# A change to a kernel

A Trainium2 kernel in Tile for eight cores. Each change is traced through the code before it is run; then its result is given, and at the end why.

## The inputs

From the reference program:

~~~python
kernel_name = 'mk_adj_resnorm_d4_adj_128_ca932c'
~~~

The reference program's inputs, by name, type and shape, before any split over the cores:

~~~text
x: bfloat16 [3327, 128]
adj: bfloat16 [3327, 3327]
L0_gnn_W: bfloat16 [128, 128]
L0_gnn_b: bfloat16 [128]
L1_gnn_Wq: bfloat16 [1024, 128]
L1_gnn_Wk: bfloat16 [1024, 128]
L1_gnn_Wv: bfloat16 [1024, 128]
L1_gnn_Wo: bfloat16 [128, 1024]
L2_gnn_W: bfloat16 [128, 128]
L2_gnn_b: bfloat16 [128]
L3_gnn_weight: bfloat16 [128, 128]
L3_gnn_att_src: bfloat16 [1, 128]
L3_gnn_att_dst: bfloat16 [1, 128]
~~~

## The kernel

This version passes the check below.

~~~python
import concourse.bass as bass
from concourse import mybir
from concourse.kernels.custom_comms.mesh import tile_mesh_allgather_device
from concourse.expressions import smin, smax
from concourse.masks import make_identity
F32 = mybir.dt.float32
BF = mybir.dt.bfloat16
AF = mybir.ActivationFunctionType
OP = mybir.AluOpType
AX = mybir.AxisListType
ET = mybir.EngineType
N = 3327
D = 128
NR = 416
PR = 104
Q = 4
T = 26
NB = 16
TOK = N * 8
GROUPS = [list(range(8))]
FLAT = 480000
SCALE = D ** -0.5
def input_shard_spec():
    return {}
def kernel(tc, ins, outs):
    nc = tc.nc
    x_d, adj_d = ins["x"], ins["adj"]
    out_d = outs[0]
    pid = nc.sync.partition_id()
    last = pid // 7
    start = nc.sync.snap(smin(pid * NR, N - NR))
    def dram(name, shape, dt=BF):
        return nc.dram_tensor(name, shape, dt)
    h0g = dram("h0g", [(8 * NR + 1) * D])
    eg = dram("eg", [8, 128, T * NR])
    flat = [dram(nm, [FLAT]) for nm in ("qf", "kf", "vf", "of")]
    yb, yg = dram("yb", [2 * D], F32), dram("yg", [9 * 2 * D], F32)
    h2g = dram("h2g", [(8 * NR + 1) * D])
    DW = D + 2
    h3g = dram("h3g", [(8 * NR + 1) * DW])
    def gather(dst, src, pattern=None, stream=None):
        tile_mesh_allgather_device(tc, dst, src, pattern, replica_groups=GROUPS, stream=stream)
    def gather_rows(g, own, width):
        dst = g[0:8 * NR * width].rearrange("(r p f) -> r p f", r=8, p=PR)
        gather(dst, own.rearrange("p q f -> p (q f)"), "R p f -> S R p f")
    from contextlib import ExitStack
    with ExitStack() as top:
        const = top.enter_context(tc.tile_pool(name="const", bufs=1))
        small = top.enter_context(tc.tile_pool(name="small", bufs=2))
        identb = const.tile([128, 128], BF, name="identb")
        make_identity(nc, identb[:])
        identf = const.tile([128, 128], F32, name="identf")
        make_identity(nc, identf[:])
        nc.scalar.preload_act_table_set("natural_log_exp_and_others")
        zrow = const.tile([1, 1024], BF, name="zrow")
        nc.vector.memset(zrow[:], 0.0)
        zrowf = const.tile([1, 256], F32, name="zrowf")
        nc.vector.memset(zrowf[:], 0.0)
        adjT = const.tile([128, T, NR + 1], BF, name="adjT")
        xT0 = const.tile([PR + 1, Q, D], F32, name="xres")
        r0 = const.tile([PR + 1, Q], F32, name="r0")
        r2 = const.tile([PR + 1, Q], F32, name="r2")
        w0T = const.tile([D, D], BF, name="w0T")
        b0 = const.tile([PR + 1, D], BF, name="b0")
        w2 = const.tile([D, D], BF, name="w2")
        b2 = const.tile([PR, D], BF, name="b2")
        w3n = const.tile([D, D], BF, name="w3n")
        w3T = const.tile([D, D], BF, name="w3T")
        att = const.tile([D, 2], BF, name="att")
        watt = const.tile([D, 2], BF, name="watt")
        watb = const.tile([D, 128], BF, name="watb")
        woT = const.tile([128, 8, D], BF, name="woT")
        def row_bcast(dst, src):
            nc.scalar.dma_start(out=dst, in_=src.rearrange("(o f) -> o f", o=1).to_broadcast([PR, D]))
        def layernorm(dst, src):
            P_ = src.shape[0]
            stats = small.tile([P_, Q, 6], F32, name="stats%d" % P_)
            mv = small.tile([P_, Q, 2], F32, name="mv%d" % P_)
            rstd = small.tile([P_, Q], F32, name="rstd%d" % P_)
            epst = small.tile([P_, Q], F32, name="epst%d" % P_)
            for q in range(Q):
                nc.vector.bn_stats(stats[:, q, :], src[:, q, :])
                nc.vector.bn_aggr(mv[:, q, :], stats[:, q, :])
            nc.vector.tensor_scalar(epst[:], mv[:, :, 1], 1e-5, None, OP.add)
            nc.scalar.activation(rstd[:], epst[:], AF.Ln)
            nc.scalar.activation(rstd[:], rstd[:], AF.Exp, scale=-0.5)
            for q in range(Q):
                nc.vector.tensor_scalar(dst[:, q, :], src[:, q, :], mv[:, q, 0:1], rstd[:, q:q + 1],
                                        OP.subtract, OP.mult)
        def load_gathered(dst, g, W=D):
            gf = g[:]
            nc.sync.dma_start(out=dst[0:112], in_=gf[0:2912 * W].rearrange("(p e) -> p e", p=112).rearrange("p (t f) -> p t f", t=T))
            nc.sync.dma_start(out=dst[112:128], in_=gf[2913 * W:3329 * W].rearrange("(p e) -> p e", p=16).rearrange("p (t f) -> p t f", t=T))
        def own_rows(flat_ap):
            return flat_ap.rearrange("(p q f) -> p q f", p=PR, q=Q)
        for g, W in ((h0g, D), (h2g, D), (h3g, DW)):
            nc.gpsimd.dma_start(out=g[8 * NR * W:(8 * NR + 1) * W].rearrange("(o f) -> o f", o=1), in_=zrow[:, 0:W])
        nc.gpsimd.dma_start(out=yg[8 * 256:9 * 256].rearrange("(o f) -> o f", o=1), in_=zrowf[:])
        for f in flat[0:3]:
            nc.gpsimd.dma_start(out=f[417 * 1024:418 * 1024].rearrange("(o f) -> o f", o=1), in_=zrow[:])
        for rr in (0, 1, 416, 417):
            nc.gpsimd.dma_start(out=flat[3][rr * 1024:(rr + 1) * 1024].rearrange("(o f) -> o f", o=1), in_=zrow[:])
        pe_ = top.enter_context(tc.tile_pool(name="ebuf", bufs=2))
        E0 = pe_.tile([128, T, NR], BF, name="E")
        NX = NR + 1
        PX = PR + 1
        RQ = [PR, PR, PR, PX]
        with tc.tile_pool(name="pa", bufs=1) as pa, tc.tile_pool(name="psa", bufs=1, space=bass.MemoryType.PSUM) as psa:
            adjn = pa.tile([PX, Q, N], BF, name="adjn")
            junk = pa.tile([PX, N], BF, name="junk")
            prev = nc.sync.snap(smax(start - 1, 0))
            asrc = adj_d[bass.ds(start, NR), :].rearrange("(p q) m -> p q m", q=Q)
            xo = pa.tile([PX, Q, D], BF, name="xo")
            nc.vector.memset(xo[:], 0.0)
            w0n = pa.tile([D, D], BF, name="w0n")
            nc.scalar.dma_start(out=w0n[:], in_=ins["L0_gnn_W"][:, :])
            nc.scalar.dma_start(out=b0[:], in_=ins["L0_gnn_b"][:].rearrange("(o f) -> o f", o=1).to_broadcast([PX, D]))
            nc.sync.dma_start(out=xo[0:PR], in_=x_d[bass.ds(start, NR), :].rearrange("(p q) f -> p q f", q=Q))
            for q in range(Q - 1):
                nc.sync.dma_start(out=adjn[0:PR, q, :], in_=asrc[:, q, :])
            nc.sync.dma_start(out=adjn[PR:PX, Q - 1, :], in_=adj_d[bass.ds(prev, 1), :])
            nc.sync.dma_start(out=adjn[0:PR, Q - 1, :], in_=asrc[:, Q - 1, :])
            nc.sync.dma_start(out=xo[PR:PX, Q - 1, :], in_=x_d[bass.ds(prev, 1), :])
            wn, wT = [], []
            for nm in ("Wk", "Wq", "Wv"):
                t_ = pa.tile([128, 8, D], BF, name="n" + nm)
                nc.sync.dma_start(out=t_[:], in_=ins["L1_gnn_" + nm][:, :].rearrange("(c p) f -> p c f", p=128))
                wn.append(t_)
                wT.append(pa.tile([D, 8, 128], BF, name="t" + nm))
            won = pa.tile([D, 1024], BF, name="won")
            nc.sync.dma_start(out=won[:], in_=ins["L1_gnn_Wo"][:, :])
            nc.sync.dma_start(out=b2[:], in_=ins["L2_gnn_b"][:].rearrange("(o f) -> o f", o=1).to_broadcast([PR, D]))
            nc.sync.dma_start(out=w2[:], in_=ins["L2_gnn_W"][:, :])
            nc.sync.dma_start(out=w3n[:], in_=ins["L3_gnn_weight"][:, :])
            nc.sync.dma_start(out=att[:, 0:1], in_=ins["L3_gnn_att_src"][0:1, :].rearrange("o f -> f o"))
            nc.sync.dma_start(out=att[:, 1:2], in_=ins["L3_gnn_att_dst"][0:1, :].rearrange("o f -> f o"))
            ms = ExitStack()
            ms.enter_context(tc.manual_schedule(engines={ET.PE, ET.Activation}))
            def bank(bufs=5):
                return psa.tile([128, 512], F32, name="big", bufs=bufs)
            def trs(dst, srcs, eng):
                k, m = srcs[0].shape[0], srcs[0].shape[1]
                pt = bank()[:].bitcast(BF)
                for i, s in enumerate(srcs):
                    nc.tensor.transpose(pt[0:m, i * 128:i * 128 + k], s, identb[0:k, 0:k])
                eng(dst, pt[0:m, 0:len(srcs) * 128].rearrange("m (n k) -> m n k", k=128)[:, :, 0:k])
            trs(w0T[:].unsqueeze(1), [w0n[:]], nc.vector.tensor_copy)
            xT = pa.tile([D, Q, PX], BF, name="xTb")
            trs(xT[:], [xo[:, q, :] for q in range(Q)], nc.vector.tensor_copy)
            rs = small.tile([PX, Q], F32, name="rs")
            nc.vector.memset(rs[:], 0.0)
            for q in range(Q):
                if q % 2 == 0:
                    nc.vector.reduce_sum(rs[0:RQ[q], q:q + 1], adjn[0:RQ[q], q, :], axis=AX.X)
                else:
                    nc.scalar.activation(junk[0:RQ[q]], adjn[0:RQ[q], q, :], AF.Copy, accum_out=rs[0:RQ[q], q:q + 1])
            nc.vector.tensor_scalar(rs[:], rs[:], 1.0, None, OP.add)
            lg = small.tile([PX, Q], F32, name="lg")
            lg2 = small.tile([PX, Q], F32, name="lg2")
            msk = small.tile([PX, Q], F32, name="msk")
            rsc = small.tile([PX, Q], F32, name="rsc")
            nc.vector.tensor_scalar(rsc[:], rs[:], 1e-18, None, OP.max)
            nc.vector.tensor_scalar(msk[:], rs[:], 0.0, None, OP.is_gt)
            nc.scalar.activation(lg[:], rsc[:], AF.Ln)
            nc.scalar.activation(r0[:], lg[:], AF.Exp, scale=-0.5)
            nc.vector.tensor_tensor(r0[:], r0[:], msk[:], OP.mult)
            nc.scalar.activation(lg2[:], rs[:], AF.Ln)
            nc.scalar.activation(r2[:], lg2[:], AF.Exp, scale=-0.5)
            h0 = pa.tile([PX, Q, D], BF, name="h0")
            ph = psa.tile([PX, Q, D], F32, name="pacc", bufs=2)
            for q in range(Q):
                nc.tensor.matmul(ph[:, q, :], xT[:, q, :], w0T[:], start=True, stop=True)
            hf = pa.tile([PX, Q, D], F32, name="hf")
            nc.vector.tensor_tensor(hf[:], ph[:], b0[:].unsqueeze(1).to_broadcast([PX, Q, D]), OP.add)
            nc.vector.tensor_tensor(h0[:], hf[:], r0[:].unsqueeze(2).to_broadcast([PX, Q, D]), OP.mult)
            gather_rows(h0g, h0[0:PR], D)
            nc.gpsimd.memset(adjT[:, T - 1, :], 0.0)
            nc.gpsimd.memset(E0[:, T - 1, :], 0.0)
            for t in range(T):
                np_ = 128 if t < T - 1 else 127
                if t % 2 == 0:
                    pt = bank()[:].bitcast(BF)
                o = (t % 2) * 512
                for q in range(Q):
                    nc.tensor.transpose(pt[0:np_, o + q * PR:o + q * PR + RQ[q]],
                                        adjn[0:RQ[q], q, t:t + 26 * (np_ - 1) + 1:26], identb[0:RQ[q], 0:RQ[q]])
                if t < T - 2 and t % 2 == 1:
                    nc.vector.tensor_copy(adjT[:, t - 1:t + 1, :], pt.rearrange("p (a e) -> p a e", a=2)[:, :, 0:NX])
                elif t >= T - 2:
                    nc.vector.tensor_copy(adjT[0:np_, t, :], pt[0:np_, o:o + NX])
            for i in range(3):
                trs(wT[i][:], [wn[i][:, c, :] for c in range(8)], nc.scalar.copy)
            trs(woT[:], [won[:, c * 128:(c + 1) * 128] for c in range(8)], nc.scalar.copy)
            trs(w3T[:].unsqueeze(1), [w3n[:]], nc.vector.tensor_copy)
            for t in range(0, T - 2, 3):
                nc.scalar.activation(E0[:, t:t + 3, :], adjT[:, t:t + 3, 0:NR], AF.Exp, scale=2.0)
            nc.scalar.activation(E0[:, T - 2, :], adjT[:, T - 2, 0:NR], AF.Exp, scale=2.0)
            nc.scalar.activation(E0[0:127, T - 1, :], adjT[0:127, T - 1, 0:NR], AF.Exp, scale=2.0)
            hg = pa.tile([128, T, D], BF, name="hg")
            load_gathered(hg, h0g)
            po = psa.tile([PX, Q, D], F32, name="pacc", bufs=2)
            for q in range(Q):
                for t in range(T):
                    nc.tensor.matmul(po[0:RQ[q], q, :], adjT[:, t, q * PR:q * PR + RQ[q]], hg[:, t, :],
                                     start=(t == 0), stop=(t == T - 1))
            y = pa.tile([PX, Q, D], F32, name="y")
            x1 = pa.tile([PX, Q, D], BF, name="x1bf")
            nc.vector.memset(y[:], 0.0)
            for q in range(Q):
                R = RQ[q]
                nc.vector.tensor_tensor(y[0:R, q], po[0:R, q], h0[0:R, q], OP.add)
                nc.vector.scalar_tensor_tensor(y[0:R, q], y[0:R, q], r0[0:R, q:q + 1], xo[0:R, q], OP.mult, OP.add)
            layernorm(xT0, y)
            nc.vector.tensor_copy(x1[:], xT0[:])
            x1T = pa.tile([D, Q, PX], BF, name="x1T")
            trs(x1T[:], [x1[:, q, :] for q in range(Q)], nc.vector.tensor_copy)
            bufs3 = []
            for i, fi in enumerate((1, 0, 2)):
                buf = pa.tile([PX, Q, 1024], BF, name="qkvbuf%d" % i)
                for q in range(Q):
                    R = RQ[q]
                    for hf_ in range(2):
                        pq = bank()
                        nc.tensor.matmul(pq[0:R], x1T[:, q, 0:R], wT[i][:, 4 * hf_:4 * hf_ + 4, :], start=True, stop=True)
                        if hf_ == 0:
                            nc.vector.tensor_copy(buf[0:R, q, 0:512], pq[0:R])
                        else:
                            nc.scalar.copy(buf[0:R, q, 512:1024], pq[0:R])
                eng = nc.sync if i < 2 else nc.scalar
                eng.dma_start(out=flat[fi][0:1024].rearrange("(o f) -> o f", o=1), in_=buf[PR:PX, Q - 1, :])
                eng.dma_start(out=flat[fi][1024:417 * 1024].rearrange("(p q f) -> p q f", p=PR, q=Q), in_=buf[0:PR])
            pw = psa.tile([128, 512], F32, name="pacc", bufs=2)
            nc.tensor.matmul(pw[:, 0:2], w3n[:], att[:], start=True, stop=True)
            nc.vector.tensor_copy(watt[:], pw[:, 0:2])
            nc.vector.tensor_copy(watb[:], pw[:, 1:2].to_broadcast([128, 128]))
            ms.close()
        off = nc.sync.snap(last * 1024 + 1024 - pid * 128)
        cc = [nc.sync.snap((pid + k) % 8) for k in range(8)]
        tok0 = [nc.sync.snap(off + smin(c * (NR * 8), (N - NR) * 8)) for c in cc]
        corr = const.tile([PR, Q, D], F32, name="corr")
        att_s = ExitStack()
        pb = att_s.enter_context(tc.tile_pool(name="pb", bufs=1, reuse_waits="tile"))
        kc = pb.tile([128, NB, 208], BF, name="kc")
        vc = pb.tile([128, NB, 208], BF, name="vc")
        qc = pb.tile([PR, 8, NB, 32], BF, name="qc")
        kp = pb.tile([128, T, 4, 32], BF, name="kp")
        qps = [pb.tile([PR, Q, 4, 32], BF, name="qp%d" % i) for i in range(4)]
        pk = att_s.enter_context(tc.tile_pool(name="kq", bufs=1, reuse_waits="tile"))
        KT = pk.tile([128, 4, T, 128], BF, name="KT")
        QT = pk.tile([128, 4, 2, NR], BF, name="QT")
        V = pk.tile([128, NB, T, 9], BF, name="V")
        O = pk.tile([PR, 8, NB, Q, 8], BF, name="O")
        pw_ = att_s.enter_context(tc.tile_pool(name="pw", bufs=4, reuse_waits="tile"))
        pss = att_s.enter_context(tc.tile_pool(name="pss", bufs=1, space=bass.MemoryType.PSUM, reuse_waits="tile"))
        def batches(f, o, b0_, nb, length):
            base = f[bass.ds(o, NB * TOK)].rearrange("(b z) -> b z", z=TOK)
            return base[b0_:b0_ + nb, 0:length]
        def load_kv(dst, f, g):
            a_ = f[bass.ds(off + 4 * g * TOK, 128 * 208)].rearrange("(p e) -> p e", p=128)
            src_ = bass.AP(a_.tensor, a_.offset, [(208, 128), (TOK, 4), (1, 208)], runtime_checks=a_.runtime_checks)
            nc.sync.dma_start(out=dst[:, 4 * g:4 * g + 4, :], in_=src_)
        def load_q(k):
            nc.sync.dma_start(out=qc[:, k], in_=batches(flat[0], tok0[k], 0, NB, NR * 8).rearrange("b (p e) -> p b e", p=PR))
        load_kv(kc, flat[1], 0)
        load_q(0)
        load_kv(vc, flat[2], 0)
        for g in range(1, 4):
            load_kv(kc, flat[1], g)
            load_kv(vc, flat[2], g)
        for k in range(1, 8):
            load_q(k)
        nc.gpsimd.memset(kp[:], 0.0)
        for qp in qps:
            nc.gpsimd.memset(qp[:], 0.0)
        nc.gpsimd.memset(V[:], 1.0)
        def pad_k(g, eng):
            eng.tensor_copy(kp[:, :, :, 0:8], kc[:, 4 * g:4 * g + 4, :].rearrange("p j (t h) -> p t j h", h=8))
        def pad_q(g, k, eng):
            eng.tensor_copy(qps[g][:, :, :, 0:8], qc[:, k, 4 * g:4 * g + 4, :].rearrange("p j (q h) -> p q j h", h=8))
        def tr_k(g, t, i, ps):
            nc.tensor.transpose(ps[:].bitcast(BF)[:, i * 128:(i + 1) * 128], kp[:, t].rearrange("p j e -> p (j e)"), identb[:])
        def ev_k(g, t0, n_, ps, eng):
            eng(KT[:, g, t0:t0 + n_, :], ps[:].bitcast(BF)[:, 0:n_ * 128].rearrange("p (n e) -> p n e", n=n_))
        def tr_q(g, k, q, ps):
            nc.tensor.transpose(ps[:].bitcast(BF)[:, q * PR:(q + 1) * PR],
                                qps[g][:, q].rearrange("p j e -> p (j e)"), identb[0:PR, 0:PR])
        def ev_q(g, k, ps, eng):
            eng(QT[:, g, k % 2, :], ps[:].bitcast(BF)[:, 0:NR])
        PIECE = 3
        LAG = 2
        S = [pss.tile([128, PIECE, 512], F32, name="S%d" % i) for i in range(2)]
        accs = [pss.tile([128, 512], F32, name="acc%d" % i) for i in range(2)]
        for a_ in accs:
            nc.vector.memset(a_[:], 0.0)
        Et = [E0] + [None] * 7
        QC = T * NR
        QB = 22
        WB = 492
        edge = [0]
        for b in range(QB):
            edge.append(edge[-1] + (WB if b < (QC - QB * (WB - 2)) // 2 else WB - 2))
        assert edge[-1] == QC
        def segments(b):
            x, end, out_ = edge[b], edge[b + 1], []
            while x < end:
                e = min(end, (x // NR + 1) * NR)
                out_.append((x // NR, x % NR, x % NR + e - x, x - edge[b]))
                x = e
            return out_
        segs = [segments(b) for b in range(QB)]
        items = [(qd, b, j) for qd in range(32) for b in range(QB) for j in range(4)]
        pieces = [items[i:i + PIECE] for i in range(0, len(items), PIECE)]
        L = len(pieces)
        hooks = {}
        def at(i, fn):
            hooks.setdefault(i, []).append(fn)
        def p0(qd):
            return 4 * QB * qd // PIECE
        def load_E(k):
            e_ = pe_.tile([128, T, NR], BF, name="E")
            nc.sync.dma_start(out=e_[:].rearrange("p t r -> p (t r)"),
                              in_=eg[bass.ds(cc[k], 1), :, :].rearrange("o p f -> (o p) f"))
            Et[k] = e_
        def qk(i):
            for u, (qd, b, j) in enumerate(pieces[i]):
                for t, n0, n1, o in segs[b]:
                    nc.tensor.matmul(S[i % 2][:, u, o:o + n1 - n0], KT[32 * j:32 * j + 8, qd % 4, t, :],
                                     QT[32 * j:32 * j + 8, qd % 4, qd // 4 % 2, n0:n1], start=True, stop=True)
        Pt = {}
        def ex(i):
            its = pieces[i]
            n_ = len(its)
            p_ = pw_.tile([128, PIECE, WB], BF, name="P")
            Pt[i] = p_
            nc.scalar.activation(p_[:, 0:n_, :], S[i % 2][:, 0:n_, 0:WB], AF.Exp, scale=SCALE)
            a = 0
            while a < n_:
                e = a
                while e < n_ and its[e][0:2] == its[a][0:2]:
                    e += 1
                qd, b, _ = its[a]
                w = edge[b + 1] - edge[b]
                er = Et[qd // 4][:].rearrange("p t n -> p (t n)")[:, edge[b]:edge[b + 1]]
                nc.vector.tensor_tensor(p_[:, a:e, 0:w], p_[:, a:e, 0:w], er.unsqueeze(1).to_broadcast([128, e - a, w]), OP.mult)
                a = e
        def fin_tr(qd, ev, q):
            nc.tensor.transpose(accs[qd % 2][:].bitcast(BF)[0:PR, q * 128:(q + 1) * 128], ev[:, q * PR:(q + 1) * PR], identb[:])
        def finish(qd):
            k, g = qd // 4, qd % 4
            fin = accs[qd % 2][:].bitcast(BF)
            f4 = fin[0:PR, 0:512].rearrange("p (q j e) -> p q j e", q=Q, e=32)
            rd = pw_.tile([PR, Q, 4, 1], F32, name="rd", bufs=2)
            nc.vector.reciprocal(rd[:], f4[:, :, :, 8:9])
            nc.vector.tensor_tensor(O[:, k, 4 * g:4 * g + 4].rearrange("p j q h -> p q j h"), f4[:, :, :, 0:8],
                                    rd[:].to_broadcast([PR, Q, 4, 8]), OP.mult)
            if k == 7:
                nc.sync.dma_start(out=batches(flat[3], tok0[k], 4 * g, 4, NR * 8).rearrange("b (p e) -> p b e", p=PR),
                                  in_=O[:, k, 4 * g:4 * g + 4].rearrange("p b q h -> p b (q h)"))
            elif g == 3:
                nc.sync.dma_start(out=batches(flat[3], tok0[k], 0, NB, NR * 8).rearrange("b (p e) -> p b e", p=PR),
                                  in_=O[:, k].rearrange("p b q h -> p b (q h)"))
        def av(i):
            p_ = Pt.pop(i)
            for u, (qd, b, j) in enumerate(pieces[i]):
                acc = accs[qd % 2]
                for t, n0, n1, o in segs[b]:
                    nc.tensor.matmul(acc[32 * j:32 * j + 9, n0:n1], V[:, 4 * (qd % 4) + j, t, :], p_[:, u, o:o + n1 - n0],
                                     start=(t == 0), stop=(t == T - 1 and n1 == NR))
                if b == QB - 1 and j == 3:
                    ev = pw_.tile([128, NR], BF, name="ev", bufs=2)
                    nc.vector.tensor_copy(ev[:], acc[:, 0:NR])
                    for q in range(Q):
                        at(i + LAG + 1 + q // 2, lambda qd=qd, ev=ev, q=q: fin_tr(qd, ev, q))
                    at(i + LAG + 2, lambda qd=qd: finish(qd))
        dve = nc.vector.tensor_copy
        for g in range(3):
            if g:
                at(p0(g), lambda g=g: pad_k(g + 1, nc.gpsimd))
                at(p0(g), lambda g=g: pad_q(g + 1, 0, nc.gpsimd))
            ps = accs[(g + 1) % 2]
            todo = [(lambda g=g, q=q, ps=ps: tr_q(g + 1, 0, q, ps)) for q in range(Q)]
            evs = {3: lambda g=g, ps=ps: ev_q(g + 1, 0, ps, dve)}
            for t0 in range(0, T, 4):
                n_ = min(4, T - t0)
                for i in range(n_):
                    todo.append(lambda g=g, t=t0 + i, i=i, ps=ps: tr_k(g + 1, t, i, ps))
                evs[len(todo) - 1] = lambda g=g, t0=t0, n_=n_, ps=ps: ev_k(g + 1, t0, n_, ps, dve)
            for n, fn in enumerate(todo):
                at(p0(g) + 6 + n * 22 // len(todo), fn)
                if n in evs:
                    at(p0(g) + 6 + n * 22 // len(todo), evs[n])
        for k in range(1, 8):
            for g in range(4):
                qd, sh = (4 * (k - 1) + g, 0) if k > 1 else (3, 4 * g)
                at(p0(qd) + 2 + sh, lambda g=g, k=k: pad_q(g, k, nc.gpsimd))
                for q in range(Q):
                    at(p0(qd) + 10 + sh + q, lambda g=g, k=k, qd=qd, q=q: tr_q(g, k, q, accs[(qd + 1) % 2]))
                at(p0(qd) + 13 + sh, lambda g=g, k=k, qd=qd: ev_q(g, k, accs[(qd + 1) % 2], dve))
        for k in range(1, 7):
            at(p0(4 * k), lambda k=k: load_E(k + 1))
        ex_ = {}
        def exch_load():
            oc = const.tile([16, 128], BF, name="oc")
            nc.sync.dma_start(out=oc[0:8], in_=flat[3][bass.ds(last * 1024, 1024)].rearrange("(c f) -> c f", c=8))
            nc.sync.dma_start(out=oc[8:16], in_=flat[3][416 * 1024:417 * 1024].rearrange("(c f) -> c f", c=8))
            ex_["oc"] = oc
        def exch_tr():
            pt = accs[0][:].bitcast(BF)
            nc.tensor.transpose(pt[:, 0:16], ex_["oc"][:], identb[0:16, 0:16])
            ocT = const.tile([128, 16], BF, name="ocT")
            nc.vector.tensor_copy(ocT[:], pt[:, 0:16])
            ex_["ocT"] = ocT
        def exch_z():
            for c in range(8):
                nc.tensor.matmul(accs[0][0:2, 128:256], ex_["ocT"][:, c::8], woT[:, c, :], start=(c == 0), stop=(c == 7))
            z = const.tile([2, D], F32, name="z")
            nc.vector.tensor_copy(z[:], accs[0][0:2, 128:256])
            nc.sync.dma_start(out=yb[:].rearrange("(o f) -> o f", o=2), in_=z[:])
            gather(yg[0:8 * 256], yb[:])
            nc.gpsimd.memset(corr[:], 0.0)
            nc.sync.dma_start(out=corr[PR - 1:PR, Q - 1, :], in_=yg[bass.ds((pid + 1) * 256, D)].rearrange("(o f) -> o f", o=1))
            nc.sync.dma_start(out=corr[0:1, 0, :], in_=yg[bass.ds((8 - last * 2) * 256 + D, D)].rearrange("(o f) -> o f", o=1))
            nc.vector.tensor_tensor(corr[:], corr[:], xT0[0:PR], OP.add)
        at(p0(29) + 6, exch_load)
        at(p0(29) + 16, exch_tr)
        at(p0(29) + 19, exch_z)
        def load_C():
            adjC = pe_.tile([128, T, NR], BF, name="E")
            nc.gpsimd.memset(adjC[:, T - 1, :], 0.0)
            acs = adj_d[:, bass.ds(start, NR)]
            nc.sync.dma_start(out=adjC[0:127], in_=acs[0:127 * T, :].rearrange("(p t) i -> p t i", t=T))
            nc.sync.dma_start(out=adjC[127:128, 0:T - 1], in_=acs[127 * T:N, :].rearrange("(o t) i -> o t i", o=1))
            ex_["adjC"] = adjC
        at(p0(28) + 5, load_C)
        pad_k(0, nc.vector)
        pad_q(0, 0, nc.gpsimd)
        for g in range(4):
            vcp = nc.gpsimd.tensor_copy(V[:, 4 * g:4 * g + 4, :, 0:8], vc[:, 4 * g:4 * g + 4, :].rearrange("p b (t h) -> p b t h", h=8))
            if g == 0:
                pad_q(1, 0, nc.gpsimd)
        with tc.manual_schedule(engines={ET.PE, ET.Activation}):
            for q in range(Q):
                tr_q(0, 0, q, accs[1])
            ev_q(0, 0, accs[1], nc.scalar.copy)
            for i in range(4):
                n_ = min(8, T - 8 * i)
                for a in range(n_):
                    tr_k(0, 8 * i + a, a, accs[i % 2])
                ev_k(0, 8 * i, n_, accs[i % 2], dve if i % 2 == 0 else nc.scalar.copy)
            pad_k(1, nc.gpsimd)
            with tc.issue_after(vcp.ins):
                gather(eg[:, :, :], E0[:].rearrange("p t r -> p (t r)"), "R p f -> S R p f", stream="e")
            load_E(1)
            qk(0)
            for i in range(L + LAG):
                if i + 1 < L:
                    qk(i + 1)
                if i < L:
                    ex(i)
                if i >= LAG:
                    av(i - LAG)
                for fn in hooks.pop(i, []):
                    fn()
            for i in sorted(hooks):
                for fn in hooks.pop(i):
                    fn()
        adjC = ex_["adjC"]
        att_s.close()
        with tc.tile_pool(name="pd", bufs=1, reuse_waits="tile") as pd, \
                tc.tile_pool(name="psd", bufs=2, space=bass.MemoryType.PSUM, reuse_waits="tile") as psa:
            def pacc():
                return psa.tile([128, 512], F32, name="pacc", bufs=3)
            def trq(dst, src, idn, dt, eng):
                pt = psa.tile([128, 8, 128], dt, name="ptr", bufs=3)
                for q in range(Q):
                    nc.tensor.transpose(pt[:, q, 0:PR], src[:, q, :], idn[0:PR, 0:PR])
                eng(dst, pt[:, 0:Q, 0:PR])
            def v4(t):
                return t[0:PR].rearrange("p (q f) -> p q f", q=Q)
            class LN:
                def __init__(self, name):
                    self.st = pd.tile([PR, Q, 6], F32, name="st" + name)
                    self.mv = pd.tile([PR, Q, 2], F32, name="mv" + name)
                    self.rs = pd.tile([PR, Q], F32, name="rs" + name)
                    self.ep = pd.tile([PR, Q], F32, name="ep" + name)
                def add(self, src, q):
                    nc.vector.bn_stats(self.st[:, q, :], src)
                    nc.vector.bn_aggr(self.mv[:, q, :], self.st[:, q, :])
                def close(self):
                    nc.vector.tensor_scalar(self.ep[:], self.mv[:, :, 1], 1e-5, None, OP.add)
                    nc.scalar.activation(self.rs[:], self.ep[:], AF.Ln)
                    nc.scalar.activation(self.rs[:], self.rs[:], AF.Exp, scale=-0.5)
                def apply(self, dst, src, q):
                    nc.vector.tensor_scalar(dst, src, self.mv[:, q, 0:1], self.rs[:, q:q + 1], OP.subtract, OP.mult)
            ones = pd.tile([128, 1], BF, name="ones")
            nc.vector.memset(ones[:], 1.0)
            onef = pd.tile([1, 1], F32, name="onef")
            nc.vector.memset(onef[:], 1.0)
            On = pd.tile([PR, Q, 1024], BF, name="On")
            nc.sync.dma_start(out=On[:], in_=flat[3][1024:417 * 1024].rearrange("(p q f) -> p q f", p=PR, q=Q))
            OT = pd.tile([128, Q, 8, PR], BF, name="OT")
            y = pd.tile([PR, Q, D], F32, name="y1")
            py = pacc()
            ln = LN("a")
            for q in range(Q):
                pt = psa.tile([128, 8, 128], BF, name="ptr", bufs=3)
                for c in range(8):
                    nc.tensor.transpose(pt[:, c, 0:PR], On[:, q, c * 128:(c + 1) * 128], identb[0:PR, 0:PR])
                (nc.vector.tensor_copy if q % 2 else nc.scalar.copy)(OT[:, q], pt[:, :, 0:PR])
            for q in range(Q):
                for c in range(8):
                    nc.tensor.matmul(v4(py)[:, q, :], OT[:, q, c, :], woT[:, c, :], start=(c == 0), stop=(c == 7))
                nc.vector.tensor_tensor(y[:, q], v4(py)[:, q], corr[:, q], OP.add)
                ln.add(y[:, q], q)
            ln.close()
            x2 = pd.tile([PR, Q, D], F32, name="x2")
            x2b = pd.tile([PR, Q, D], BF, name="x2b")
            for q in range(Q):
                ln.apply(x2b[:, q], y[:, q], q)
            for q in range(Q):
                ln.apply(x2[:, q], y[:, q], q)
            x2T = pd.tile([D, Q, PR], BF, name="x2T")
            trq(x2T[:], x2b, identb, BF, nc.vector.tensor_copy)
            ph = pacc()
            for q in range(Q):
                nc.tensor.matmul(v4(ph)[:, q, :], x2T[:, q, :], w2[:], start=True, stop=True)
            h2 = pd.tile([PR, Q, D], BF, name="h2")
            nc.vector.tensor_tensor(h2[:], v4(ph), r2[0:PR].unsqueeze(2).to_broadcast([PR, Q, D]), OP.mult)
            gather_rows(h2g, h2[:], D)
            hg = pd.tile([128, T, D], BF, name="hg2")
            load_gathered(hg, h2g)
            po = pacc()
            y2 = pd.tile([PR, Q, D], F32, name="y2")
            ln = LN("b")
            for q in range(Q):
                for t in range(T):
                    nc.tensor.matmul(v4(po)[:, q, :], adjT[:, t, q * PR:(q + 1) * PR], hg[:, t, :],
                                     start=(t == 0), stop=(t == T - 1))
                nc.vector.tensor_tensor(y2[:, q], v4(po)[:, q], h2[:, q], OP.add)
                nc.vector.scalar_tensor_tensor(y2[:, q], y2[:, q], r2[0:PR, q:q + 1], b2[:], OP.mult, OP.add)
                nc.vector.scalar_tensor_tensor(y2[:, q], y2[:, q], 0.0, x2[:, q], OP.max, OP.add)
                ln.add(y2[:, q], q)
            ln.close()
            x3 = pd.tile([PR, Q, D], F32, name="x3")
            x3b = pd.tile([PR, Q, D], BF, name="x3b")
            for q in range(Q):
                ln.apply(x3b[:, q], y2[:, q], q)
            x3T = pd.tile([D, Q, PR], BF, name="x3T")
            trq(x3T[:], x3b, identb, BF, nc.vector.tensor_copy)
            ph, pas = pacc(), pacc()
            for q in range(Q):
                nc.tensor.matmul(v4(ph)[:, q, :], x3T[:, q, :], w3T[:], start=True, stop=True)
                nc.tensor.matmul(pas[0:PR, q:q + 1], x3T[:, q, :], watt[:, 0:1], start=True, stop=True)
            H = pd.tile([PR, Q, DW], BF, name="H")
            nc.scalar.copy(H[:, :, 0:D], v4(ph))
            nc.vector.tensor_copy(H[:, :, D], pas[0:PR, 0:Q])
            nc.vector.tensor_tensor(H[:, :, D + 1], pas[0:PR, 0:Q], H[:, :, D], OP.subtract)
            gather_rows(h3g, H[:], DW)
            for q in range(Q):
                ln.apply(x3[:, q], y2[:, q], q)
            pad_ = pacc()
            nc.tensor.matmul(pad_[:, 0:NR], watb[:], x3T[:].rearrange("d q p -> d p q"), start=True, stop=True)
            Hg = pd.tile([128, T, DW], BF, name="Hg")
            load_gathered(Hg, h3g, DW)
            asf = pd.tile([128, T], F32, name="asf")
            nc.vector.tensor_tensor(asf[:], Hg[:, :, D], Hg[:, :, D + 1], OP.add)
            as2 = pd.tile([128, T], F32, name="as2")
            nc.vector.tensor_scalar(as2[:], asf[:], 0.2, None, OP.mult)
            pZ = psa.tile([128, 512], F32, name="pZ", bufs=1)
            pD = psa.tile([1, 512], F32, name="pD", bufs=1)
            for t0 in range(0, T, 2):
                e1 = pd.tile([128, 2, NR], BF, name="e1", bufs=3)
                e2 = pd.tile([128, 2, NR], BF, name="e2", bufs=3)
                t1 = pd.tile([128, 2, NR], BF, name="t1", bufs=3)
                t2 = pd.tile([128, 2, NR], BF, name="t2", bufs=3)
                for i in range(2):
                    nc.scalar.activation(e1[:, i], pad_[:, 0:NR], AF.Exp, bias=asf[:, t0 + i:t0 + i + 1], scale=1.0)
                    nc.scalar.activation(e2[:, i], pad_[:, 0:NR], AF.Exp, bias=as2[:, t0 + i:t0 + i + 1], scale=0.2)
                nc.vector.tensor_tensor(e1[:], e1[:], e2[:], OP.max)
                nc.vector.tensor_tensor(t1[:], e1[:], adjC[:, t0:t0 + 2, :], OP.mult)
                nc.vector.tensor_tensor(t2[:], t1[:], adjC[:, t0:t0 + 2, :], OP.mult)
                for i in range(2):
                    t = t0 + i
                    nc.tensor.matmul(pD[:, 0:NR], ones[:], t1[:, i], start=(t == 0), stop=(t == T - 1))
                    nc.tensor.matmul(pZ[:, 0:NR], Hg[:, t, 0:D], t2[:, i], start=(t == 0), stop=(t == T - 1))
            zT = pd.tile([128, NR], F32, name="zT")
            dT = pd.tile([1, NR], F32, name="dT")
            nc.scalar.copy(dT[:], pD[:, 0:NR])
            nc.vector.tensor_copy(zT[:], pZ[:, 0:NR])
            pd4 = pacc()
            for q in range(Q):
                nc.tensor.matmul(pd4[0:PR, q:q + 1], dT[:, q::Q], onef[:], start=True, stop=True)
            rd4 = pd.tile([PR, Q], F32, name="rd4")
            nc.vector.reciprocal(rd4[:], pd4[0:PR, 0:Q])
            y3 = pd.tile([PR, Q, D], F32, name="y3")
            pz4 = pacc()
            ln = LN("c")
            for q in range(Q):
                nc.tensor.transpose(v4(pz4)[:, q, :], zT[:, q::Q], identf[:])
                nc.vector.scalar_tensor_tensor(y3[:, q], v4(pz4)[:, q], rd4[:, q:q + 1], x3[:, q], OP.mult, OP.add)
                ln.add(y3[:, q], q)
            ln.close()
            x4 = pd.tile([PR, Q, D], BF, name="x4")
            for q in range(Q):
                ln.apply(x4[:, q], y3[:, q], q)
            ev8 = pd.tile([PR, 8, Q * D], BF, name="ev8")
            gather(ev8[:], x4[:].rearrange("p q f -> p (q f)"), "R p f -> S p R f")
            o3 = out_d[0:7 * NR, :].rearrange("(r p q) f -> p r (q f)", r=7, p=PR)
            nc.sync.dma_start(out=o3[:, 0:4], in_=ev8[:, 0:4])
            nc.scalar.dma_start(out=o3[:, 4:7], in_=ev8[:, 4:7])
            nc.sync.dma_start(out=out_d[N - NR + 4:N, :].rearrange("(p q) f -> p (q f)", q=Q), in_=ev8[1:PR, 7])
            nc.scalar.dma_start(out=out_d[N - NR + 1:N - NR + 4, :].rearrange("(o q) f -> o (q f)", o=1), in_=ev8[0:1, 7, D:])
~~~

## The check

Each version is built for the chip and then run in the instruction-level simulator with its race detector on. The run must end, and the outputs must be finite and agree with the reference within bounds. A version can fail by a data race, a semaphore race, a deadlock, NaN or inf, wrong values, a read of memory that it has not written, or a refusal by the build. The simulator fills memory that was never written with NaN and refuses most reads of bytes that still belong to an earlier tile. Tile gives a tile its slot at its first write; tiles of one tag take their slots in the order in which the code first writes them, while other ready work may be reordered; a deadlock over slots is found when the kernel is built.

## Change 1, to the kernel above

~~~diff
--- before.py
+++ after.py
@@ -28,12 +28,16 @@
     out_d = outs[0]
     pid = nc.sync.partition_id()
     last = pid // 7
+    pida = nc.scalar.partition_id()
+    starta = nc.scalar.snap(smin(pida * NR, N - NR))
     start = nc.sync.snap(smin(pid * NR, N - NR))
     def dram(name, shape, dt=BF):
         return nc.dram_tensor(name, shape, dt)
     h0g = dram("h0g", [(8 * NR + 1) * D])
     eg = dram("eg", [8, 128, T * NR])
     flat = [dram(nm, [FLAT]) for nm in ("qf", "kf", "vf", "of")]
+    HEAD = 129
+    head = [dram(nm, [HEAD * 1024]) for nm in ("qh", "kh", "vh")]
     yb, yg = dram("yb", [2 * D], F32), dram("yg", [9 * 2 * D], F32)
     h2g = dram("h2g", [(8 * NR + 1) * D])
     DW = D + 2
@@ -72,7 +76,7 @@
         woT = const.tile([128, 8, D], BF, name="woT")
         def row_bcast(dst, src):
             nc.scalar.dma_start(out=dst, in_=src.rearrange("(o f) -> o f", o=1).to_broadcast([PR, D]))
-        def layernorm(dst, src):
+        def layernorm(dst, src, keep=None):
             P_ = src.shape[0]
             stats = small.tile([P_, Q, 6], F32, name="stats%d" % P_)
             mv = small.tile([P_, Q, 2], F32, name="mv%d" % P_)
@@ -87,6 +91,10 @@
             for q in range(Q):
                 nc.vector.tensor_scalar(dst[:, q, :], src[:, q, :], mv[:, q, 0:1], rstd[:, q:q + 1],
                                         OP.subtract, OP.mult)
+            if keep is not None:
+                kept.append(lambda: [nc.vector.tensor_scalar(keep[:, q, :], src[:, q, :], mv[:, q, 0:1], rstd[:, q:q + 1],
+                                                             OP.subtract, OP.mult) for q in range(Q)])
+        kept = []
         def load_gathered(dst, g, W=D):
             gf = g[:]
             nc.sync.dma_start(out=dst[0:112], in_=gf[0:2912 * W].rearrange("(p e) -> p e", p=112).rearrange("p (t f) -> p t f", t=T))
@@ -113,14 +121,15 @@
             xo = pa.tile([PX, Q, D], BF, name="xo")
             nc.vector.memset(xo[:], 0.0)
             w0n = pa.tile([D, D], BF, name="w0n")
-            nc.scalar.dma_start(out=w0n[:], in_=ins["L0_gnn_W"][:, :])
-            nc.scalar.dma_start(out=b0[:], in_=ins["L0_gnn_b"][:].rearrange("(o f) -> o f", o=1).to_broadcast([PX, D]))
-            nc.sync.dma_start(out=xo[0:PR], in_=x_d[bass.ds(start, NR), :].rearrange("(p q) f -> p q f", q=Q))
-            for q in range(Q - 1):
-                nc.sync.dma_start(out=adjn[0:PR, q, :], in_=asrc[:, q, :])
+            nc.sync.dma_start(out=adjn[0:PR, 0, :], in_=asrc[:, 0, :])
+            nc.scalar.dma_start(out=xo[0:PR], in_=x_d[bass.ds(starta, NR), :].rearrange("(p q) f -> p q f", q=Q))
+            nc.sync.dma_start(out=adjn[0:PR, 1, :], in_=asrc[:, 1, :])
+            nc.sync.dma_start(out=adjn[0:PR, 2, :], in_=asrc[:, 2, :])
             nc.sync.dma_start(out=adjn[PR:PX, Q - 1, :], in_=adj_d[bass.ds(prev, 1), :])
             nc.sync.dma_start(out=adjn[0:PR, Q - 1, :], in_=asrc[:, Q - 1, :])
             nc.sync.dma_start(out=xo[PR:PX, Q - 1, :], in_=x_d[bass.ds(prev, 1), :])
+            nc.sync.dma_start(out=w0n[:], in_=ins["L0_gnn_W"][:, :])
+            nc.sync.dma_start(out=b0[:], in_=ins["L0_gnn_b"][:].rearrange("(o f) -> o f", o=1).to_broadcast([PX, D]))
             wn, wT = [], []
             for nm in ("Wk", "Wq", "Wv"):
                 t_ = pa.tile([128, 8, D], BF, name="n" + nm)
@@ -149,11 +158,19 @@
             trs(xT[:], [xo[:, q, :] for q in range(Q)], nc.vector.tensor_copy)
             rs = small.tile([PX, Q], F32, name="rs")
             nc.vector.memset(rs[:], 0.0)
-            for q in range(Q):
-                if q % 2 == 0:
-                    nc.vector.reduce_sum(rs[0:RQ[q], q:q + 1], adjn[0:RQ[q], q, :], axis=AX.X)
-                else:
-                    nc.scalar.activation(junk[0:RQ[q]], adjn[0:RQ[q], q, :], AF.Copy, accum_out=rs[0:RQ[q], q:q + 1])
+            rh = small.tile([PX, Q], F32, name="rh")
+            nc.vector.memset(rh[:], 0.0)
+            def rsum_v(q, dst, a, e):
+                nc.vector.reduce_sum(dst[0:RQ[q], q:q + 1], adjn[0:RQ[q], q, a:e], axis=AX.X)
+            def rsum_a(q, dst, a, e):
+                nc.scalar.activation(junk[0:RQ[q], a:e], adjn[0:RQ[q], q, a:e], AF.Copy, accum_out=dst[0:RQ[q], q:q + 1])
+            HN = 1600
+            rsum_v(0, rs, 0, N)
+            rsum_a(1, rs, 0, N)
+            for q in (2, 3):
+                rsum_v(q, rs, 0, HN)
+                rsum_a(q, rh, HN, N)
+            nc.vector.tensor_tensor(rs[:], rs[:], rh[:], OP.add)
             nc.vector.tensor_scalar(rs[:], rs[:], 1.0, None, OP.add)
             lg = small.tile([PX, Q], F32, name="lg")
             lg2 = small.tile([PX, Q], F32, name="lg2")
@@ -210,8 +227,7 @@
                 R = RQ[q]
                 nc.vector.tensor_tensor(y[0:R, q], po[0:R, q], h0[0:R, q], OP.add)
                 nc.vector.scalar_tensor_tensor(y[0:R, q], y[0:R, q], r0[0:R, q:q + 1], xo[0:R, q], OP.mult, OP.add)
-            layernorm(xT0, y)
-            nc.vector.tensor_copy(x1[:], xT0[:])
+            layernorm(x1, y, keep=xT0)
             x1T = pa.tile([D, Q, PX], BF, name="x1T")
             trs(x1T[:], [x1[:, q, :] for q in range(Q)], nc.vector.tensor_copy)
             bufs3 = []
@@ -226,9 +242,12 @@
                             nc.vector.tensor_copy(buf[0:R, q, 0:512], pq[0:R])
                         else:
                             nc.scalar.copy(buf[0:R, q, 512:1024], pq[0:R])
-                eng = nc.sync if i < 2 else nc.scalar
-                eng.dma_start(out=flat[fi][0:1024].rearrange("(o f) -> o f", o=1), in_=buf[PR:PX, Q - 1, :])
-                eng.dma_start(out=flat[fi][1024:417 * 1024].rearrange("(p q f) -> p q f", p=PR, q=Q), in_=buf[0:PR])
+                nc.sync.dma_start(out=head[fi][0:1024].rearrange("(o f) -> o f", o=1), in_=buf[PR:PX, Q - 1, :])
+                nc.sync.dma_start(out=head[fi][1024:HEAD * 1024].rearrange("(p q f) -> p q f", p=32, q=Q), in_=buf[0:32])
+                bufs3.append((fi, buf))
+            for fi, buf in bufs3:
+                nc.scalar.dma_start(out=flat[fi][1024:417 * 1024].rearrange("(p q f) -> p q f", p=PR, q=Q), in_=buf[0:PR])
+            kept.pop()()
             pw = psa.tile([128, 512], F32, name="pacc", bufs=2)
             nc.tensor.matmul(pw[:, 0:2], w3n[:], att[:], start=True, stop=True)
             nc.vector.tensor_copy(watt[:], pw[:, 0:2])
@@ -255,15 +274,17 @@
         def batches(f, o, b0_, nb, length):
             base = f[bass.ds(o, NB * TOK)].rearrange("(b z) -> b z", z=TOK)
             return base[b0_:b0_ + nb, 0:length]
+        def quad0(f, o, parts, n):
+            a_ = f[bass.ds(o, parts * n)].rearrange("(p e) -> p e", p=parts)
+            return bass.AP(a_.tensor, a_.offset, [(n, parts), (TOK, 4), (1, n)], runtime_checks=a_.runtime_checks)
         def load_kv(dst, f, g):
-            a_ = f[bass.ds(off + 4 * g * TOK, 128 * 208)].rearrange("(p e) -> p e", p=128)
-            src_ = bass.AP(a_.tensor, a_.offset, [(208, 128), (TOK, 4), (1, 208)], runtime_checks=a_.runtime_checks)
-            nc.sync.dma_start(out=dst[:, 4 * g:4 * g + 4, :], in_=src_)
+            nc.sync.dma_start(out=dst[:, 4 * g:4 * g + 4, :], in_=quad0(f, off + 4 * g * TOK, 128, 208))
         def load_q(k):
             nc.sync.dma_start(out=qc[:, k], in_=batches(flat[0], tok0[k], 0, NB, NR * 8).rearrange("b (p e) -> p b e", p=PR))
-        load_kv(kc, flat[1], 0)
-        load_q(0)
-        load_kv(vc, flat[2], 0)
+        load_kv(kc, head[1], 0)
+        nc.sync.dma_start(out=qc[:, 0, 0:4], in_=quad0(head[0], tok0[0], PR, 32))
+        load_kv(vc, head[2], 0)
+        nc.sync.dma_start(out=qc[:, 0, 4:NB], in_=batches(flat[0], tok0[0], 4, NB - 4, NR * 8).rearrange("b (p e) -> p b e", p=PR))
         for g in range(1, 4):
             load_kv(kc, flat[1], g)
             load_kv(vc, flat[2], g)
@@ -278,9 +299,9 @@
         def pad_q(g, k, eng):
             eng.tensor_copy(qps[g][:, :, :, 0:8], qc[:, k, 4 * g:4 * g + 4, :].rearrange("p j (q h) -> p q j h", h=8))
         def tr_k(g, t, i, ps):
-            nc.tensor.transpose(ps[:].bitcast(BF)[:, i * 128:(i + 1) * 128], kp[:, t].rearrange("p j e -> p (j e)"), identb[:])
+            nc.tensor.transpose(ps[:, i * 128:(i + 1) * 128], kp[:, t].rearrange("p j e -> p (j e)"), identb[:])
         def ev_k(g, t0, n_, ps, eng):
-            eng(KT[:, g, t0:t0 + n_, :], ps[:].bitcast(BF)[:, 0:n_ * 128].rearrange("p (n e) -> p n e", n=n_))
+            eng(KT[:, g, t0:t0 + n_, :], ps[:, 0:n_ * 128].rearrange("p (n e) -> p n e", n=n_))
         def tr_q(g, k, q, ps):
             nc.tensor.transpose(ps[:].bitcast(BF)[:, q * PR:(q + 1) * PR],
                                 qps[g][:, q].rearrange("p j e -> p (j e)"), identb[0:PR, 0:PR])
@@ -373,6 +394,10 @@
                         at(i + LAG + 1 + q // 2, lambda qd=qd, ev=ev, q=q: fin_tr(qd, ev, q))
                     at(i + LAG + 2, lambda qd=qd: finish(qd))
         dve = nc.vector.tensor_copy
+        def half(t0):
+            return 512 - t0 // 4 % 2 * 512
+        def bfv(ps):
+            return ps[:].bitcast(BF)
         for g in range(3):
             if g:
                 at(p0(g), lambda g=g: pad_k(g + 1, nc.gpsimd))
@@ -383,8 +408,8 @@
             for t0 in range(0, T, 4):
                 n_ = min(4, T - t0)
                 for i in range(n_):
-                    todo.append(lambda g=g, t=t0 + i, i=i, ps=ps: tr_k(g + 1, t, i, ps))
-                evs[len(todo) - 1] = lambda g=g, t0=t0, n_=n_, ps=ps: ev_k(g + 1, t0, n_, ps, dve)
+                    todo.append(lambda g=g, t=t0 + i, i=i, ps=ps, o=half(t0): tr_k(g + 1, t, i, bfv(ps)[:, o:o + 512]))
+                evs[len(todo) - 1] = lambda g=g, t0=t0, n_=n_, ps=ps, o=half(t0): ev_k(g + 1, t0, n_, bfv(ps)[:, o:o + 512], dve)
             for n, fn in enumerate(todo):
                 at(p0(g) + 6 + n * 22 // len(todo), fn)
                 if n in evs:
@@ -399,6 +424,20 @@
         for k in range(1, 7):
             at(p0(4 * k), lambda k=k: load_E(k + 1))
         ex_ = {}
+        PE_ = 64
+        On = const.tile([PR, Q, 1024], BF, name="On")
+        OT = const.tile([128, Q, 8, PR], BF, name="OT")
+        orows = flat[3][1024:417 * 1024].rearrange("(p q f) -> p q f", p=PR, q=Q)
+        def early_load():
+            nc.sync.dma_start(out=On[0:PE_], in_=orows[0:PE_])
+        def early_tr(q, c):
+            nc.tensor.transpose(accs[0][:].bitcast(BF)[:, q % 2 * 512 + c * 64:q % 2 * 512 + c * 64 + PE_],
+                                On[0:PE_, q, c * 128:(c + 1) * 128], identb[0:PE_, 0:PE_])
+            if c == 7:
+                dve(OT[:, q, :, 0:PE_], accs[0][:].bitcast(BF)[:, q % 2 * 512:q % 2 * 512 + 512].rearrange("p (c e) -> p c e", c=8))
+        at(p0(31) + 8, early_load)
+        for n in range(32):
+            at(p0(31) + 14 + n * 14 // 32, lambda n=n: early_tr(n // 8, n % 8))
         def exch_load():
             oc = const.tile([16, 128], BF, name="oc")
             nc.sync.dma_start(out=oc[0:8], in_=flat[3][bass.ds(last * 1024, 1024)].rearrange("(c f) -> c f", c=8))
@@ -433,7 +472,7 @@
             ex_["adjC"] = adjC
         at(p0(28) + 5, load_C)
         pad_k(0, nc.vector)
-        pad_q(0, 0, nc.gpsimd)
+        pad_q(0, 0, nc.vector)
         for g in range(4):
             vcp = nc.gpsimd.tensor_copy(V[:, 4 * g:4 * g + 4, :, 0:8], vc[:, 4 * g:4 * g + 4, :].rearrange("p b (t h) -> p b t h", h=8))
             if g == 0:
@@ -445,8 +484,8 @@
             for i in range(4):
                 n_ = min(8, T - 8 * i)
                 for a in range(n_):
-                    tr_k(0, 8 * i + a, a, accs[i % 2])
-                ev_k(0, 8 * i, n_, accs[i % 2], dve if i % 2 == 0 else nc.scalar.copy)
+                    tr_k(0, 8 * i + a, a, accs[i % 2][:].bitcast(BF))
+                ev_k(0, 8 * i, n_, accs[i % 2][:].bitcast(BF), dve if i % 2 == 0 else nc.scalar.copy)
             pad_k(1, nc.gpsimd)
             with tc.issue_after(vcp.ins):
                 gather(eg[:, :, :], E0[:].rearrange("p t r -> p (t r)"), "R p f -> S R p f", stream="e")
@@ -496,17 +535,15 @@
             nc.vector.memset(ones[:], 1.0)
             onef = pd.tile([1, 1], F32, name="onef")
             nc.vector.memset(onef[:], 1.0)
-            On = pd.tile([PR, Q, 1024], BF, name="On")
-            nc.sync.dma_start(out=On[:], in_=flat[3][1024:417 * 1024].rearrange("(p q f) -> p q f", p=PR, q=Q))
-            OT = pd.tile([128, Q, 8, PR], BF, name="OT")
+            nc.sync.dma_start(out=On[PE_:PR], in_=orows[PE_:PR])
             y = pd.tile([PR, Q, D], F32, name="y1")
             py = pacc()
             ln = LN("a")
             for q in range(Q):
                 pt = psa.tile([128, 8, 128], BF, name="ptr", bufs=3)
                 for c in range(8):
-                    nc.tensor.transpose(pt[:, c, 0:PR], On[:, q, c * 128:(c + 1) * 128], identb[0:PR, 0:PR])
-                (nc.vector.tensor_copy if q % 2 else nc.scalar.copy)(OT[:, q], pt[:, :, 0:PR])
+                    nc.tensor.transpose(pt[:, c, 0:PR - PE_], On[PE_:PR, q, c * 128:(c + 1) * 128], identb[PE_:PR, PE_:PR])
+                (nc.vector.tensor_copy if q % 2 else nc.scalar.copy)(OT[:, q, :, PE_:PR], pt[:, :, 0:PR - PE_])
             for q in range(Q):
                 for c in range(8):
                     nc.tensor.matmul(v4(py)[:, q, :], OT[:, q, c, :], woT[:, c, :], start=(c == 0), stop=(c == 7))
@@ -517,8 +554,6 @@
             x2b = pd.tile([PR, Q, D], BF, name="x2b")
             for q in range(Q):
                 ln.apply(x2b[:, q], y[:, q], q)
-            for q in range(Q):
-                ln.apply(x2[:, q], y[:, q], q)
             x2T = pd.tile([D, Q, PR], BF, name="x2T")
             trq(x2T[:], x2b, identb, BF, nc.vector.tensor_copy)
             ph = pacc()
@@ -527,6 +562,8 @@
             h2 = pd.tile([PR, Q, D], BF, name="h2")
             nc.vector.tensor_tensor(h2[:], v4(ph), r2[0:PR].unsqueeze(2).to_broadcast([PR, Q, D]), OP.mult)
             gather_rows(h2g, h2[:], D)
+            for q in range(Q):
+                ln.apply(x2[:, q], y[:, q], q)
             hg = pd.tile([128, T, D], BF, name="hg2")
             load_gathered(hg, h2g)
             po = pacc()
~~~

### Trace

**Step 1. Hunks in order.**
- Adds `pida`, `starta` on the scalar engine, and DRAM tensors `head` ("qh", "kh", "vh") of 129 × 1024 elements each.
- `layernorm` gains `keep`, deferring a second output through `kept`.
- Input DMAs are reordered; `xo` moves to the scalar queue, `w0n` and `b0` to sync.
- Row sums of `q` 2 and 3 are split at 1600, with a new small tile `rh`.
- `layernorm(x1, y, keep=xT0)` writes bf16 first.
- Row 0 and the first 128 own rows of q, k, v go to `head`; `flat[fi]` gets only `[1024:417*1024]`.
- `quad0` reads batches 0 to 3 from `head` for `kc`, `vc` and `qc[:, 0, 0:4]`; the other `qc` and key/value loads stay on `flat`.
- `tr_k`, `ev_k` take a bf16 view; `half` alternates halves of an acc bank.
- `On`, `OT` move to `const`; 64 partitions are loaded and transposed early through `accs[0]`.
- `pad_q(0, 0, ...)` moves to vector.
- The tail handles partitions 64 to 103; `x2` is applied after the gather.

**Step 2. Input loads and row sums.** `starta` has the formula of `start`, so `xo[0:PR]` gets the same rows. The scalar DMA follows the vector memset of `xo`, a tile dependency that Tile orders. Is `rh` read before it is written? `nc.vector.memset(rh[:], 0.0)` covers every element, columns 0 and 1 keep zero, and columns 2 and 3 receive the sums of `HN:N`. Column 3 covers 105 partitions and `adjn` row 104 is loaded for `Q - 1`. Nothing missing there.

**Step 3. Deferred layernorm.** `kept` is bound before the first call. `mv105` and `rstd105` are allocated once, so the deferred lambda still finds its statistics. `y` is not rewritten. `xT0` is written by `kept.pop()()` before its use in `exch_z`.

**Step 4. `head` bounds.** `off = last*1024 + 1024 - pid*128`. By core: pid 0 gives 1024, pid 1 gives 896, pid 6 gives 256, pid 7 gives 1152. `TOK` is 26616. `quad0(head[1], off, 128, 208)` ends at off + 3·26616 + 26624; for pid 7 that is 1152 + 79848 + 26624 = 107624, below 129·1024 = 132096. The q read for pid 7 starts at 1152 + 23288 and ends at 24440 + 79848 + 3328 = 107616. Both lie inside what is written: `[0:1024]` from `buf[PR:PX]` and `[1024:HEAD*1024]` from 32 partitions × 4 rows. The source shape (104, 4, 32) equals `qc[:, 0, 0:4]`. The `head` reads hold.

**Step 5. Who still reads row 0 of `flat`?** The removed line was `eng.dma_start(out=flat[fi][0:1024]..., in_=buf[PR:PX, Q - 1, :])`. The writers of `flat[0]` that remain are the zeroing of row 417 and `flat[fi][1024:417*1024]`. Elements 0 to 1023 of `flat[0]`, `flat[1]`, `flat[2]` therefore have no writer.

Readers, one at a time:
- `load_kv(..., flat, g)` for g = 1 to 3 begins at off + 4·26616·g, at least 106720. Clear of row 0.
- `qc[:, 0, 4:NB]` begins at batch 4, again past 106464. Clear.
- `load_q(k)` for k = 1 to 7 is unchanged: `batches(flat[0], tok0[k], 0, NB, NR * 8)`, which includes batch 0 and starts at `tok0[k]`.

`tok0[k] = off + smin(c * 3328, 23288)` with `c = (pid + k) % 8`. Take pid 1: at k = 7, c = 0, so `tok0[7]` = 896. Batch 0 then covers `flat[0][896:4224]`, and `[896:1024]` is in row 0. For pid 3, off = 640, k = 5 gives c = 0 and the read is `[640:3968]`, with 384 elements unwritten. For pid 6, off = 256, k = 2, 768 elements unwritten. Pid 0 has c = 0 only at k = 0, served by `head`; pid 7 has off 1152. So cores 1 to 6 all read bytes of `qf` that no instruction writes.

Could `head[0]` stand in? It is a separate DRAM tensor named "qh", and `load_q` names `flat[0]`. No line copies one to the other. The values are needed: core pid's 16 batches start 128·pid elements before its own first row, inside the previous row.

**Step 6. Where that goes.** For pid 1, 128 elements at 32 per partition fill partitions 0 to 3 of `qc[:, 7, 0]`. `pad_q(0, 7, ...)` copies them to `qps[0]` and `tr_q` transposes them, so NaN would reach `QT` and then `S` and `exp`. The first event is still the DMA out of unwritten `qf`, issued before the attention loop.

**Step 7. Early `On` work.** p0(31) = 88·31/3 = 909. The last item of quad 30 has index 2727, piece 909; its `av` runs at i = 911, its transposes at 912 and 913, its `finish` at 913. `early_load` sits at 917 and reads rows 1 to 256 of `flat[3]`, elements up to 263168; with off 256 that reaches batch 9, and quad 30 stores batches 8 to 11. The stores precede the load in code, and Tile orders the DRAM dependency. `early_tr` runs from 923 to 936 on `accs[0]`, while quad 31 accumulates in `accs[1]`; L is 939. No overlap of use.

**Step 8. Tail transposes.** `On[PE_:PR]` and `identb[PE_:PR, PE_:PR]` both start at partition 64, a legal row-tile start, with 40 rows. `OT` columns 0 to 63 and 64 to 103 are each written once before the `woT` matmuls. `x2` keeps its inputs `y` and `ln` from the first set, since `ln = LN("b")` comes later in the code.

**Step 9. Halves of the acc bank.** `half(0)` is 512, `half(4)` is 0, `half(24)` is 512. `tr_q` uses 0 to 415, so the first key group avoids it; each later group follows the evacuation of its own half in code order.

**Step 10. Space.** `const` grows by 8192 + 6656 bytes. During attention the sum is about 49148 const, 768 small, 43264 `ebuf`, 32256 `pb`, 48960 `pk`, 13600 `pw`: near 188000 bytes, against about 212992 usable. It fits by a wide margin, so no refusal comes from here.

**Step 11. Weighing.** One fault is certain on every schedule: on cores 1 to 6, `load_q(8 - pid)` reads `flat[0][off:1024]`, whose only writer was removed when row 0 went to `head`. NaN further on is its consequence. No race, deadlock or build refusal was found ahead of it. The forecast is a failure by a read of never-written memory, with NaN in the output as the second way the same fault could be reported.

Verdict before the run: it reads memory that it has not written, or goes out of bounds (chance of passing: 4 in 100).

### Result

The version produced NaN or inf.

~~~text
concourse.bass_interp.WorkerFailure: Worker process crashed during simulation: 2 (exit code 1), 3 (exit code 1), 4 (exit code 1), 5 (exit code 1), 6 (exit code 1), 7 (exit code 1)
Worker 2 raised bass_rust.NonfiniteError: qf has 128 nan elements, 0.2403846153846154%
(The other workers' errors are in this exception's `raised`, and on stderr.)
~~~

## Trying a fix

Step 5 found it. The message's 128 NaN elements of `qf` match its pid 1 read `[896:1024]`, and 0.2403846% makes the read 53248 = 16 × 3328 elements, one `load_q`. Worker 2 is likely pid 1. The repair writes row 0 of `flat` again, beside the `head` copy.

~~~diff
--- before.py
+++ after.py
@@ -247,4 +247,5 @@
                 bufs3.append((fi, buf))
             for fi, buf in bufs3:
+                nc.scalar.dma_start(out=flat[fi][0:1024].rearrange("(o f) -> o f", o=1), in_=buf[PR:PX, Q - 1, :])
                 nc.scalar.dma_start(out=flat[fi][1024:417 * 1024].rearrange("(p q f) -> p q f", p=PR, q=Q), in_=buf[0:PR])
             kept.pop()()
~~~

`buf[PR:PX, Q - 1, :]` already holds the previous row for all three tensors, so `flat[0][0:1024]` gains the right values before `load_q` reads it, and Tile orders that dependency. No tile is added, so space is unchanged. The remaining risk is a fault in the late stages that the early stop hid, such as the early `On` transposes; their piece numbers and regions hold on recount. Chance of passing: 90 in 100.

The patched version passed the check.

The pass confirms that `load_q` now finds values in row 0 and that no further fault shows in the simulator; the patched version was not run on a chip. The patch cures the fault and keeps `head`, giving up only the removal of three row writes, of which `flat[0]` alone needs one. Reading batches 0 to 3 for k = 1 to 7 through `quad0(head[0], tok0[k], PR, 32)`, with the later batches still from `flat[0]`, should also serve, since every such read ends below the 107616 of step 4; that version was not run.

## Why change 1 failed

The rule is the one stated with the check: memory that was never written holds NaN, and a version can fail by a read of it. Ordering cannot help where no instruction supplies the value. In the first kernel the write of `flat[fi][0:1024]` from `buf[PR:PX, Q - 1, :]`, issued for q from the sync queue, protected `load_q`.

On a chip the fault does harm (not run): those elements are live queries, carried by `pad_q`, `tr_q` and `ev_q` into `QT`, and no printed line gives them a value.

The trace in hindsight. The trace reached the true cause. Step 5 decided it, by going through the readers left on `flat` one at a time, and step 6 placed the first event at the DMA out of `qf`, where the error indeed arose. The recount of offsets and of pieces 909, 917, 923 to 936 and L = 939 holds. Step 10 has a slip: its figures add to 187996, but 768 for `small` is what the ten printed tiles give only if each is padded to 32 bytes, while its `const` and `pw` are unpadded. Unpadded, `small` takes 512 and the total is 187740, so its conclusion stands. The last sentence of step 5 holds for cores 1 to 6 only, since `off` is 1024 on pid 0 and 1152 on pid 7. The pass of the patched version settles, for the simulator only, the doubts closed in steps 2, 3, 4, 7, 8 and 9. What step 6 says of NaN in `QT`, `S` and `exp` is not run, since the simulator stopped earlier.

To carry over. When a change sends part of a DRAM buffer's contents to a new buffer, list every remaining reader of the old one and compare the whole range that it reads on each core with what is still written there, including reads in later loop trips that the change does not touch.
